# A change to a kernel

A Trainium2 kernel in raw Bass. Each change is traced through the code before it is run; then its result is given, and at the end why.

## The inputs

From the reference program:

~~~python
kernel_name = 'mk_dlrm_tower_d1_rec_r8_28bdd8'
~~~

The reference program's inputs, by name, type and shape:

~~~text
r_dense_t: float32 [512, 256]
ids: int32 [512, 26]
tbl_0: float32 [1250, 64]
tbl_1: float32 [12500, 64]
tbl_2: float32 [12500, 64]
tbl_3: float32 [1250, 64]
tbl_4: float32 [12500, 64]
tbl_5: float32 [1250, 64]
tbl_6: float32 [1250, 64]
tbl_7: float32 [1000, 64]
tbl_8: float32 [1250, 64]
tbl_9: float32 [1250, 64]
tbl_10: float32 [1000, 64]
tbl_11: float32 [1250, 64]
tbl_12: float32 [1250, 64]
tbl_13: float32 [1000, 64]
tbl_14: float32 [1000, 64]
tbl_15: float32 [125000, 64]
tbl_16: float32 [125000, 64]
tbl_17: float32 [1000, 64]
tbl_18: float32 [12500, 64]
tbl_19: float32 [1250, 64]
tbl_20: float32 [1250, 64]
tbl_21: float32 [1000, 64]
tbl_22: float32 [125000, 64]
tbl_23: float32 [12500, 64]
tbl_24: float32 [12500, 64]
tbl_25: float32 [1000, 64]
W_top1: float32 [768, 512]
b_top1: float32 [512]
W_top2: float32 [512, 256]
b_top2: float32 [256]
W_top3: float32 [256, 1]
L0_rec_Wd: float32 [128, 256]
L0_rec_gd: float32 [128]
L0_rec_bd: float32 [128]
L0_rec_Ws: float32 [128, 64]
L0_rec_gs: float32 [128]
L0_rec_bs: float32 [128]
L0_rec_Wsi: float32 [32, 26]
L0_rec_gsi: float32 [32]
L0_rec_bsi: float32 [32]
L0_rec_Wl: float32 [512, 528]
L0_rec_gl: float32 [512]
L0_rec_bl: float32 [512]
~~~

## The kernel

This version passes the check below. Parts that the changes do not touch are left out, as marked.

~~~python
from contextlib import ExitStack
import numpy as np
import concourse.bass as bass
from concourse import mybir
ALU = mybir.AluOpType
ACT = mybir.ActivationFunctionType
AX_X = mybir.AxisListType.X
F32 = mybir.dt.float32
BF16 = mybir.dt.bfloat16
I32 = mybir.dt.int32
P = 128
EPS = 1e-5
B = 512
NF = 26
D = 64
E = 128
PR = 32
DENSE = 256
OUT = 512
KEPT = 384
H1 = 512
H2 = 256
GROUP = 128
NG = B // GROUP
TILES = GROUP * NF // P
PAIRS = TILES // 2
HALF = TILES // 2
QS = 16
QUARTERS = GROUP // QS
ITEMS = PR + 2
SLOTS = QS // 2
NZ = GROUP // 2
KC = PR // 8
ROW_ONE, ROW_S, ROW_XS = 32, 64, 96
ROWS_X = ROW_XS + 1
def span(tile):
    k = tile % HALF
    return P * k // NF, (P * k + P - 1) // NF
SPANS = [span(k)[1] - span(k)[0] + 1 for k in range(HALF)]
AT = [sum(SPANS[:k]) for k in range(HALF)]
NSPAN = sum(SPANS)
def pieces(tile):
    lo, hi = span(tile)
    base = (tile // HALF) * (HALF * P // NF)
    out = []
    for q in range(QUARTERS):
        a, b = max(base + lo, QS * q), min(base + hi, QS * q + QS - 1)
        if a <= b:
            out.append((q, (a - QS * q) * PR, (b - a + 1) * PR, (AT[tile % HALF] + a - base - lo) * PR))
    return out
LAST_PAIR = [((QS * NF * (q + 1) - 1) // P) // 2 for q in range(QUARTERS)]
FIRST_TILE = [QS * NF * q // P for q in range(QUARTERS)]
STEPS = NG * PAIRS
T_AHEAD, U_AHEAD = 4, 2
NORM_LAG, GRAM_LAG, COPY_LAG = 1, 2, 3
def due(step, lag):
    g, j = divmod(step - lag, PAIRS)
    return [(g, q) for q in range(QUARTERS) if LAST_PAIR[q] == j and 0 <= g < NG]
def gram_entry(p, k):
    i, c = p % PR, 4 * k + p // PR
    return None if i == c else (i, c) if i > c else (PR - 1 - i, PR - 1 - c)
NTU, NPY = 3, 3
def wait_if_any(eng, semaphore, value):
    if value > 0:
        eng.wait_ge(semaphore, value)
def dlrm_tower(nc, t):
    ctx = ExitStack()
    with ctx:
        def sb(name, shape, dt=F32):
            return ctx.enter_context(nc.sbuf_tensor(name, shape, dt))
        def pb(name, shape):
            return ctx.enter_context(nc.psum_tensor(name, shape, F32))
        def sem(name):
            return ctx.enter_context(nc.semaphore(name))
        index_parts = sb("index_parts", [P, NG * TILES + HALF], I32)
        ids, bases = index_parts[:, 0:NG * TILES], index_parts[:, NG * TILES:]
        rows_at = sb("rows_at", [P, 2, HALF], I32)
        emb = sb("emb", [P, TILES, D])
        embT = sb("embT", [P, PAIRS, P])
        proj = sb("proj", [P, PAIRS, 2, E])
        junk = sb("junk", [P, 2, E])
# ... lines 82 to 84 left out
        ysq = sb("ysq", [P, 2, QS, PR])
        y_ms = sb("y_ms", [P, QUARTERS, QS])
        y_sd = sb("y_sd", [P, QUARTERS, QS])
        y_r = sb("y_r", [P, QUARTERS, QS])
        T = sb("T", [P, GROUP, ITEMS])
        gram = sb("gram", [2 * PR, 2, ITEMS, NZ])
        zn = sb("zn", [P, KC, 2, NZ])
        zr = sb("zr", [P, KC, 2, NZ])
        zx = sb("zx", [P, 2, NZ])
        f_bn = sb("f_bn", [P, 6])
        f_mv = sb("f_mv", [P, 2])
# ... lines 96 to 131 left out
        wl = sb("wl", [P, KC, OUT])
        wlx = sb("wlx", [PR, OUT])
        wl5 = sb("wl5", [P, OUT])
# ... lines 135 to 151 left out
        TU = [pb(f"tu{i}", [P, 512]) for i in range(NTU)]
        PY = [pb(f"py{i}", [P, QS, PR]) for i in range(NPY)]
        PZ = pb("pz", [P, 512])
        PZv = PZ[:, 0:SLOTS * ITEMS].rearrange("p (b c) -> p b c", c=ITEMS)
        PF = pb("pf", [P, 512])
        l_ids = sem("l_ids")
# ... lines 158 to 160 left out
        l_dense = sem("l_dense")
        l_late = sem("l_late")
        rows_ready = sem("rows_ready")
        gathered = [sem(f"gathered{j}") for j in range(PAIRS)]
        consts_ready = sem("consts_ready")
        t_done = sem("t_done")
        u_done = sem("u_done")
        y_done = sem("y_done")
        z_done = sem("z_done")
        f_done = sem("f_done")
        tz_done = sem("tz_done")
        m1_done = sem("m1_done")
        m2_done = sem("m2_done")
        m3_done = sem("m3_done")
# ... lines 175 to 186 left out
        gram_ready = sem("gram_ready")
        f_sd_ready = sem("f_sd_ready")
        zT_ready = sem("zT_ready")
        h1_ready = sem("h1_ready")
        h2_ready = sem("h2_ready")
        y_ready = sem("y_ready")
# ... lines 193 to 196 left out
        zx_xs_ready = sem("zx_xs_ready")
        wl5_ready = sem("wl5_ready")
# ... lines 199 to 206 left out
        wl_ready = sem("wl_ready")
# ... lines 208 to 217 left out
        stacked = sem("stacked")
        turned = sem("turned")
        merged = sem("merged")
# ... lines 221 to 223 left out
        def _(sp):
            sp.dma_start(index_parts[:, :], t["index_parts"]).then_inc(l_ids, 16)
            sp.dma_start(proj_w[:, :], t["proj_w"]).then_inc(l_proj, 16)
            sp.dma_start(bias9[:, 0:E], t["bs"].partition_broadcast(9)).then_inc(l_nine, 16)
            sp.dma_start(sel9[:, :, :], t["sel9"]).then_inc(l_nine, 16)
            sp.wait_ge(gathered[0], 32)
            for dst, src in ((wl, "wl"), (wlx, "wlx"), (gb, "gb"), (sel, "sel"), (gbsi, "gbsi"), (mask, "mask"),
                             (glbl, "glbl"), (w1, "w1"), (b1, "b1"), (w2, "w2"), (b2, "b2"), (w3, "w3")):
                sp.dma_start(dst[tuple(slice(None) for _ in dst.shape)], t[src]).then_inc(l_late, 16)
            sp.wait_ge(y_ready, NG)
            sp.dma_start(t["out"].rearrange("b one -> one b"), y_row[:, :]).then_inc(stored, 16)
            sp.wait_ge(stored, 16)
        @block.gpsimd
        def _(pool):
            pool.memset(eps[:, :], EPS).then_inc(consts_ready, 1)
            pool.memset(ones[:, :], 1.0).then_inc(consts_ready, 1)
            pool.wait_ge(l_ids, 16)
            def gather_half(g, half):
                if g:
                    pool.wait_ge(t_done, (g - 1) * PAIRS + (HALF + 1) // 2 + half * (HALF // 2))
                pool.tensor_tensor(rows_at[:, half, :], ids[:, g * TILES + half * HALF:g * TILES + (half + 1) * HALF],
                                   bases, ALU.add).then_inc(rows_ready, 1)
                pool.wait_ge(rows_ready, g * 2 + half + 1)
                for k in range(half * HALF, (half + 1) * HALF):
                    pool.indirect_dma_start(
                        emb[:, k, :], None, t["tables"],
                        bass.IndirectOffsetOnAxis(ap=rows_at[:, half, k - half * HALF:k - half * HALF + 1], axis=0),
                    ).then_inc(gathered[k // 2], 16)
            gather_half(0, 0)
            pool.memset(T[:, :, PR + 1:PR + 2], 1.0).then_inc(consts_ready, 1)
            pool.memset(fold[:, :, :], 0.0).then_inc(consts_ready, 1)
            pool.memset(foldx[:, :], 0.0).then_inc(consts_ready, 1)
            pool.memset(zx[:, :, :], 0.0).then_inc(consts_ready, 1)
            pool.wait_ge(consts_ready, 6)
            pool.memset(zx[ROW_ONE:ROW_ONE + 1, :, :], 1.0).then_inc(consts_ready, 1)
            pool.wait_ge(consts_ready, 7)
            gather_half(0, 1)
            for g in range(1, NG):
                gather_half(g, 0)
                gather_half(g, 1)
        @block.tensor
        def _(pe):
            def transposes(g, j):
                pe.wait_ge(gathered[j], g * 32 + 32)
                wait_if_any(pe, proj_ready, g * PAIRS + j + 1 - NTU)
                pe.transpose(TU[(PAIRS * g + j) % NTU][:, 0:P], emb[:, 2 * j:2 * j + 2, :].rearrange("p t d -> p (t d)"),
                             ident).then_inc(t_done, 1)
            def project(g, j):
                pe.wait_ge(embT_ready, g * PAIRS + j + 1)
                pe.matmul(TU[(PAIRS * g + j) % NTU][:, P:P + 2 * E], embT[:, j, :], proj_w[:, P:],
                          start=True, stop=True).then_inc(u_done, 1)
            def combine(g, j):
                pe.wait_ge(proj_ready, g * PAIRS + j + 1)
                for tile in (2 * j, 2 * j + 1):
                    if g == 0 and tile < HALF:
                        pe.wait_ge(wbd_ready, tile + 1)
                    for q, col, n, at in pieces(tile):
                        if tile == FIRST_TILE[q]:
                            wait_if_any(pe, T_ready, g * QUARTERS + q + 1 - NPY)
                            pe.matmul(PY[(QUARTERS * g + q) % NPY][:, :, :].rearrange("p b c -> p (b c)"), bias_l[:, :],
                                      bias_r[:, :, :].rearrange("p b c -> p (b c)"),
                                      start=True, stop=False, skip_group_check=True)
                        mm = pe.matmul(PY[(QUARTERS * g + q) % NPY][:, :, :].rearrange("p b c -> p (b c)")[:, col:col + n],
                                       proj[:, j, tile % 2, :],
                                       wbd[:, :, :].rearrange("p b c -> p (b c)")[:, at:at + n],
                                       start=False, stop=col + n == QS * PR, skip_group_check=True)
                mm.then_inc(y_done, 1)
            def gram_products(g, q):
                pe.wait_ge(T_ready, g * QUARTERS + q + 1)
                if q == 0:
                    pe.wait_ge(xcol_ready, g + 1)
                wait_if_any(pe, gram_ready, g * QUARTERS + q)
                for s in range(QS):
                    h, b = s % 2, s // 2
                    of = T[:, QS * q + s, 0:ITEMS]
                    mm = pe.matmul(PZ[PR * h:PR * h + PR, ITEMS * b:ITEMS * (b + 1)], of[:, 0:PR], of,
                                   start=True, stop=True)
                mm.then_inc(z_done, 1)
            def flat_layer(g):
                pe.wait_ge(merged, g + 1)
                pe.wait_ge(zx_xs_ready, g + 1)
                wait_if_any(pe, y_ready, g)
                for k in range(KC):
                    pe.matmul(PF[:, :], zn[:, k, :, :].rearrange("p h b -> p (h b)"), wl[:, k, :],
                              start=(k == 0), stop=False)
                pe.matmul(PF[:, :], zx[0:ROWS_X, :, :].rearrange("p h b -> p (h b)"), wl5[0:ROWS_X, :],
                          start=False, stop=True).then_inc(f_done, 1)
            def z_transposes(g):
                pe.wait_ge(znorm_ready, g + 1)
                for c in range(KEPT // P):
                    mm = pe.transpose(PF[:, P * c:P * c + P], znorm[:, P * c:P * c + P], ident)
                mm.then_inc(tz_done, 1)
            def mlp1(g):
                pe.wait_ge(zT_ready, g + 1)
                for m in range(H1 // P):
                    for n, c in enumerate((3, 4, 0, 1, 2)):
                        rhs = zT[:, c, :] if c < 3 else denseT[:, c - 3, bass.ds(g * GROUP, GROUP)]
                        mm = pe.matmul(PF[:, P * m:P * m + P], w1[:, c, P * m:P * m + P], rhs,
                                       start=(n == 0), stop=(n == 4))
                mm.then_inc(m1_done, 1)
            def mlp2(g):
                pe.wait_ge(h1_ready, g + 1)
                for m in range(H2 // P):
                    for c in range(H1 // P):
                        mm = pe.matmul(PF[:, P * m:P * m + P], w2[:, c, P * m:P * m + P], h1[:, c, :],
                                       start=(c == 0), stop=(c == H1 // P - 1))
                mm.then_inc(m2_done, 1)
            def mlp3(g):
                pe.wait_ge(h2_ready, g + 1)
                for c in range(H2 // P):
                    mm = pe.matmul(PF[0:1, 0:GROUP], w3[:, c:c + 1], h2[:, c, :],
                                   start=(c == 0), stop=(c == H2 // P - 1))
                mm.then_inc(m3_done, 1)
            def before(g, step):
                if step == 5:
                    flat_layer(g)
                if step == 7:
                    z_transposes(g)
                if step == 8:
                    mlp1(g)
                if step == 10:
                    mlp2(g)
                if step == 11:
                    mlp3(g)
            def bias_sums():
                pe.wait_ge(wsi_ready, 1)
                pe.matmul(PZ[0:9, 0:PR], ones[0:NF, :], wsi_rows[0:NF, 0, :], start=True, stop=True).then_inc(sc_done, 1)
            def x_projected():
                pe.wait_ge(wd_ready, 1)
                pe.wait_ge(l_dense, 32)
                for g in range(NG):
                    for c in range(DENSE // P):
                        mm = pe.matmul(PF[:, E * g:E * g + E], denseT[:, c, GROUP * g:GROUP * (g + 1)], wdT[:, c, :],
                                       start=(c == 0), stop=(c == DENSE // P - 1))
                mm.then_inc(x_done, 1)
            def x_transposes():
                pe.wait_ge(x_rows_ready, 1)
                for g in range(NG):
                    mm = pe.transpose(PF[:, GROUP * g:GROUP * (g + 1)], x_rows[:, g, :], ident)
                mm.then_inc(xt_done, 1)
            def x_sums():
                pe.wait_ge(xT_ready, 1)
                pe.matmul(PF[0:1, :], ones[:, 0:1], xT[:, :], start=True, stop=True).then_inc(xs_done, 1)
            def folded_weights():
                pe.wait_ge(fold_ready, 1)
                pe.wait_ge(xs_ready, 1)
                for k in range(KC):
                    pe.matmul(PF[0:ROWS_X, :], fold[:, k, :], wl[:, k, :], start=(k == 0), stop=False)
                pe.matmul(PF[0:ROWS_X, :], foldx[:, :], wlx[:, :], start=False, stop=True).then_inc(w5_done, 1)
            pe.wait_ge(consts_ready, 2)
            pe.wait_ge(l_proj, 16)
# ... lines 375 to 381 left out
            pe.wait_ge(bias_ready, 1)
            for pair in range(2, T_AHEAD):
                transposes(0, pair)
            for step in range(STEPS + PAIRS):
                g, j = divmod(step, PAIRS)
                if step < STEPS:
                    combine(g, j)
                if step + U_AHEAD < STEPS:
                    project(*divmod(step + U_AHEAD, PAIRS))
                if step + T_AHEAD < STEPS:
                    transposes(*divmod(step + T_AHEAD, PAIRS))
                if step == 0:
                    x_transposes()
                if step == 3:
                    x_sums()
                if step == 8:
                    folded_weights()
                if g:
                    before(g - 1, j)
                for group, quarter in due(step, GRAM_LAG):
                    gram_products(group, quarter)
                if step == PAIRS:
                    pe.wait_ge(wl5_ready, 1)
                    pe.wait_ge(wl_ready, KC)
        @block.scalar
        def _(act):
            act.dma_start(comb_w[:, :], t["comb_w"]).then_inc(l_comb, 16)
            act.dma_start(wdT[:, :, :], t["wdT"]).then_inc(l_dense, 16)
            act.dma_start(denseT[:, :, :], t["denseT"]).then_inc(l_dense, 16)
            def embT_copy(g, j):
                act.wait_ge(t_done, g * PAIRS + j + 1)
                act.activation(embT[:, j, :], TU[(PAIRS * g + j) % NTU][:, 0:P], ACT.Copy).then_inc(embT_ready, 1)
            def u_spread(g, j):
                act.wait_ge(u_done, g * PAIRS + j + 1)
                for i in range(2):
                    a = act.activation(junk[:, i, :], TU[(PAIRS * g + j) % NTU][:, P + E * i:P + E * (i + 1)], ACT.Square,
                                       scale=float(E) ** -0.5, accum_out=u_ms[:, j, i:i + 1])
                a.then_inc(u_ms_ready, 1)
                act.wait_ge(u_ms_ready, g * PAIRS + j + 1)
                act.activation(u_sd[:, j, :], u_ms[:, j, :], ACT.Sqrt, bias=eps[:, :]).then_inc(u_sd_ready, 1)
            def y_square(g, q):
                act.wait_ge(y_done, g * PAIRS + LAST_PAIR[q] + 1)
                act.activation(ysq[:, q % 2, :, :], PY[(QUARTERS * g + q) % NPY][:, :, :], ACT.Square,
                               scale=float(PR) ** -0.5).then_inc(ysq_ready, 1)
            def y_spread(g, q):
                act.wait_ge(y_ms_ready, g * QUARTERS + q + 1)
                act.activation(y_sd[:, q, :], y_ms[:, q, :], ACT.Sqrt, bias=eps[:, :]).then_inc(y_sd_ready, 1)
            def gram_copy(g, q):
                act.wait_ge(z_done, g * QUARTERS + q + 1)
                wait_if_any(act, stacked, 2 * g - 2)
                act.activation(gram[:, g % 2, :, SLOTS * q:SLOTS * (q + 1)], PZv[0:2 * PR].rearrange("p b c -> p c b"),
                               ACT.Copy).then_inc(gram_ready, 1)
            def x_columns(g):
                wait_if_any(act, z_done, g * QUARTERS)
                act.activation(T[:, :, PR], xT[:, bass.ds(g * GROUP, GROUP)], ACT.Copy).then_inc(xcol_ready, 1)
            def before(g, step):
                if step == 3:
                    wait_if_any(act, f_done, g)
                    act.activation(zx[ROW_XS:ROW_XS + 1, :, :].rearrange("p h b -> p (h b)"),
                                   xs[ROW_XS:ROW_XS + 1, g, :, :].rearrange("p h b -> p (h b)"),
                                   ACT.Copy).then_inc(zx_xs_ready, 1)
                if step == 6:
                    act.wait_ge(f_mv_ready, g + 1)
                    act.activation(f_sd[:, :], f_mv[:, 1:2], ACT.Sqrt, bias=eps[:, :]).then_inc(f_sd_ready, 1)
                if step == 7:
                    act.wait_ge(tz_done, g + 1)
                    for c in range(KEPT // P):
                        a = act.activation(zT[:, c, :].rearrange("p (b h) -> p h b", h=2),
                                           PF[:, P * c:P * c + P].rearrange("p (h b) -> p h b", h=2),
                                           ACT.Identity, scale=glbl[:, 0, c:c + 1], bias=glbl[:, 1, c:c + 1])
                    a.then_inc(zT_ready, 1)
                if step == 9:
                    act.wait_ge(m1_done, g + 1)
                    for m in range(H1 // P):
                        a = act.activation(h1[:, m, :], PF[:, P * m:P * m + P], ACT.Relu, bias=b1[:, m:m + 1])
                    a.then_inc(h1_ready, 1)
                if step == 10:
                    act.wait_ge(m2_done, g + 1)
                    for m in range(H2 // P):
                        a = act.activation(h2[:, m, :], PF[:, P * m:P * m + P], ACT.Relu, bias=b2[:, m:m + 1])
                    a.then_inc(h2_ready, 1)
                if step == 12:
                    act.wait_ge(m3_done, g + 1)
                    act.activation(y_row[0:1, bass.ds(g * GROUP, GROUP)], PF[0:1, 0:GROUP],
                                   ACT.Copy).then_inc(y_ready, 1)
            def x_spread():
                act.wait_ge(x_done, 1)
                for g in range(NG):
                    a = act.activation(xsq[:, g, :], PF[:, E * g:E * g + E], ACT.Square, scale=float(E) ** -0.5,
                                       accum_out=x_ms[:, g:g + 1])
                a.then_inc(x_ms_ready, 1)
                act.wait_ge(x_ms_ready, 1)
                act.activation(x_sd[:, :], x_ms[:, :], ACT.Sqrt, bias=eps[:, :]).then_inc(x_sd_ready, 1)
            def x_scaled():
                act.wait_ge(xt_done, 1)
                act.activation(xT[:, :], PF[:, :], ACT.Identity, scale=gdbd[:, 0:1],
                               bias=gdbd[:, 1:2]).then_inc(xT_ready, 1)
            act.wait_ge(consts_ready, 2)
# ... lines 480 to 485 left out
            u_spread(0, 1)
            for pair in range(2, T_AHEAD):
                embT_copy(0, pair)
            for step in range(STEPS + PAIRS):
                g, j = divmod(step, PAIRS)
                if step == PAIRS:
                    act.wait_ge(l_late, 16 * 12)
                    act.wait_ge(consts_ready, 7)
                for group, quarter in due(step, COPY_LAG):
                    gram_copy(group, quarter)
                for group, quarter in due(step, 0):
                    y_square(group, quarter)
                if step + U_AHEAD < STEPS:
                    u_spread(*divmod(step + U_AHEAD, PAIRS))
                if step + T_AHEAD < STEPS:
                    embT_copy(*divmod(step + T_AHEAD, PAIRS))
                for group, quarter in due(step, 0):
                    y_spread(group, quarter)
                if step == 1:
                    x_scaled()
                if j == 2 and g < NG:
                    x_columns(g)
                if step == 4:
                    act.wait_ge(xs_done, 1)
                    act.activation(xs[ROW_XS:ROW_XS + 1, :, :, :].rearrange("p g h b -> p g b h"),
                                   PF[0:1, :].rearrange("p (g b h) -> p g b h", g=NG, h=2),
                                   ACT.Copy).then_inc(xs_ready, 1)
                if step == 10:
                    act.wait_ge(w5_done, 1)
                    act.activation(wl5[0:ROWS_X, :], PF[0:ROWS_X, :], ACT.Copy).then_inc(wl5_ready, 1)
                if g:
                    before(g - 1, j)
        @block.vector
        def _(dve):
            steps = [0]
            def chain(ins):
                steps[0] += 1
                ins.then_inc(dve_setup, 1)
                dve.wait_ge(dve_setup, steps[0])
            def centre(w, m, n):
                chain(dve.tensor_reduce(m, w, AX_X, ALU.add))
                chain(dve.tensor_scalar(m, m, -1.0 / n, None, ALU.mult))
                bc = m.unsqueeze(2).to_broadcast([*w.shape]) if len(w.shape) == 3 else m.to_broadcast([*w.shape])
                return dve.tensor_tensor(w, w, bc, ALU.add)
            def bias_parts():
                dve.wait_ge(l_nine, 32)
# ... lines 532 to 540 left out
                chain(dve.tensor_copy(bias_l[:, :], acc9[:, 0:E]))
                dve.tensor_copy(bias_r[:, :, :], acc9[:, E:].unsqueeze(1).to_broadcast([9, QS, PR])).then_inc(bias_ready, 1)
            def place(k):
                n = SPANS[k]
                dve.tensor_tensor(wbd[:, AT[k]:AT[k] + n, :], wsi_rows[:, k, :].unsqueeze(1).to_broadcast([P, n, PR]),
                                  in_span[:, AT[k]:AT[k] + n].unsqueeze(2).to_broadcast([P, n, PR]),
                                  ALU.mult).then_inc(wbd_ready, 1)
            def x_normalised():
                dve.wait_ge(x_sd_ready, 1)
                dve.reciprocal(x_r[:, :], x_sd[:, :]).then_inc(x_r_ready, 1)
                dve.wait_ge(x_r_ready, 1)
                dve.tensor_tensor(x_rows[:, :, :], PF[:, :].rearrange("p (g e) -> p g e", e=E),
                                  x_r[:, :].unsqueeze(2).to_broadcast([P, NG, E]), ALU.mult).then_inc(x_rows_ready, 1)
            def fold_weights():
                dve.wait_ge(l_late, 16 * 12)
                dve.wait_ge(consts_ready, 7)
                ga, gB, ba, bB = (gb[:, i, :] for i in range(4))
                chain(dve.tensor_tensor(gg[:, 0, :], ga, gB, ALU.mult))
                chain(dve.tensor_tensor(gg[:, 1, :], ga, bB, ALU.mult))
                chain(dve.tensor_tensor(gg[:, 2, :], gB, ba, ALU.mult))
                chain(dve.tensor_tensor(gg[:, 3, :], ba, bB, ALU.mult))
                chain(dve.tensor_tensor(fold_b[:, :, :], sel[:, 1, :, :],
                                        gg[:, 2, :].unsqueeze(2).to_broadcast([P, KC, PR]), ALU.mult))
                to = fold[:, :, ROW_S:ROW_S + PR]
                chain(dve.tensor_tensor(to, sel[:, 0, :, :], gg[:, 1, :].unsqueeze(2).to_broadcast([P, KC, PR]), ALU.mult))
                chain(dve.tensor_tensor(to, to, fold_b[:, :, :], ALU.add))
                chain(dve.tensor_scalar(fold[:, :, ROW_ONE:ROW_ONE + 1], gg[:, 3, :].unsqueeze(2), float(E), None,
                                        ALU.mult))
                chain(dve.tensor_scalar(foldx[:, 0:PR], ident[0:PR, 0:PR], gbsi[:, 0:1], None, ALU.mult))
                dve.tensor_copy(foldx[:, ROW_XS:ROW_XS + 1], gbsi[:, 1:2]).then_inc(fold_ready, 1)
            def scale_wl(k):
                dve.wait_ge(w5_done, 1)
                dve.tensor_scalar(wl[:, k, :], wl[:, k, :], gg[:, 0, k:k + 1], None, ALU.mult).then_inc(wl_ready, 1)
            def project(g, j):
                dve.wait_ge(u_sd_ready, g * PAIRS + j + 1)
                dve.reciprocal(u_r[:, j, :], u_sd[:, j, :]).then_inc(u_r_ready, 1)
                dve.wait_ge(u_r_ready, g * PAIRS + j + 1)
                for i in range(2):
                    a = dve.scalar_tensor_tensor(out=proj[:, j, i, :], in0=TU[(PAIRS * g + j) % NTU][:, P + E * i:P + E * (i + 1)],
                                                 scalar=u_r[:, j, i:i + 1], in1=gs_b,
                                                 op0=ALU.mult, op1=ALU.mult)
                a.then_inc(proj_ready, 1)
            def y_sums(g, q):
                dve.wait_ge(ysq_ready, g * QUARTERS + q + 1)
                dve.tensor_reduce(y_ms[:, q, :], ysq[:, q % 2, :, :], AX_X, ALU.add).then_inc(y_ms_ready, 1)
            def normalise(g, q):
                dve.wait_ge(y_sd_ready, g * QUARTERS + q + 1)
                dve.reciprocal(y_r[:, q, :], y_sd[:, q, :]).then_inc(y_r_ready, 1)
                dve.wait_ge(y_r_ready, g * QUARTERS + q + 1)
                dve.tensor_tensor(T[:, QS * q:QS * (q + 1), 0:PR], PY[(QUARTERS * g + q) % NPY][:, :, :],
                                  y_r[:, q, :].unsqueeze(2).to_broadcast([P, QS, PR]), ALU.mult).then_inc(T_ready, 1)
            def stack(g, h):
                dve.wait_ge(gram_ready, g * QUARTERS + QUARTERS)
                wait_if_any(dve, f_done, g)
                of = gram[PR * h:PR * h + PR, g % 2, :, :]
                for r in range(4):
                    dve.tensor_copy(zn[PR * r:PR * r + PR, :, h, :], of[:, r:PR // 2:4, :])
                    dve.tensor_copy(zr[PR * r:PR * r + PR, :, h, :], of[:, PR - 1 - r:PR // 2 - 1:-4, :])
                dve.tensor_copy(zx[0:PR, h, :], of[:, PR, :])
                dve.tensor_copy(zx[ROW_S:ROW_S + PR, h, :], of[:, PR + 1, :]).then_inc(stacked, 1)
            def merge(g):
                dve.wait_ge(stacked, 2 * g + 2)
                flat = zr[:, :, :, :].rearrange("p k h b -> p (k h b)")
                dve.stream_shuffle(flat, flat, [PR - 1 - i for i in range(PR)]).then_inc(turned, 1)
                dve.wait_ge(turned, g + 1)
                dve.copy_predicated(zn[:, :, :, :].rearrange("p k h b -> p k (h b)"),
                                    mask[:, :].unsqueeze(2).to_broadcast([P, KC, GROUP]),
                                    zr[:, :, :, :].rearrange("p k h b -> p k (h b)")).then_inc(merged, 1)
            def before(g, step):
                if step == 3:
                    stack(g, 0)
                if step == 4:
                    stack(g, 1)
                    merge(g)
                if step == 6:
                    dve.wait_ge(f_done, g + 1)
                    dve.bn_stats(f_bn[:, :], PF[:, :]).then_inc(f_bn_ready, 1)
                    dve.wait_ge(f_bn_ready, g + 1)
                    dve.bn_aggr(f_mv[:, :], f_bn[:, :]).then_inc(f_mv_ready, 1)
                if step == 7:
                    dve.wait_ge(f_sd_ready, g + 1)
                    dve.reciprocal(f_r[:, :], f_sd[:, :]).then_inc(f_r_ready, 1)
                    dve.wait_ge(f_r_ready, g + 1)
                    dve.tensor_scalar(znorm[:, :], PF[:, 0:KEPT], f_mv[:, 0:1], f_r[:, :],
                                      ALU.subtract, ALU.mult).then_inc(znorm_ready, 1)
            dve.wait_ge(l_proj, 16)
# ... lines 627 to 637 left out
            place(3)
            project(0, 1)
            x_normalised()
            for step in range(STEPS + PAIRS):
                g, j = divmod(step, PAIRS)
                for tile in (2 * step + 4, 2 * step + 5):
                    if tile < HALF:
                        place(tile)
                for group, quarter in due(step, NORM_LAG):
                    normalise(group, quarter)
                if g and j == 7:
                    before(g - 1, j)
                for group, quarter in due(step, 0):
                    y_sums(group, quarter)
                if step + U_AHEAD < STEPS:
                    project(*divmod(step + U_AHEAD, PAIRS))
                if step == 6:
                    fold_weights()
                if 10 <= step < 10 + KC:
                    scale_wl(step - 10)
                if g and j != 7:
                    before(g - 1, j)
def layouts(inputs):
    f32 = np.float32
    a = {k: np.asarray(v) for k, v in inputs.items()}
    tables = [a[f"tbl_{f}"] for f in range(NF)]
    base = np.cumsum([0] + [x.shape[0] for x in tables[:-1]]).astype(np.int32)
    row = np.arange(HALF * P)
    out = {"tables": np.concatenate(tables, axis=0)}
    ids = a["ids"].reshape(NG * TILES, P).T
    out["index_parts"] = np.concatenate([ids, base[row % NF].reshape(HALF, P).T], axis=1)
    wsT = np.zeros((2, D, 2, E), f32)
    wsT[0, :, 0] = wsT[1, :, 1] = a["L0_rec_Ws"].T
    out["proj_w"] = np.concatenate([np.eye(P, dtype=f32), wsT.reshape(P, 2 * E)], axis=1)
    in_span = np.zeros((P, NSPAN), f32)
    for k in range(HALF):
        for p in range(P):
            in_span[p, AT[k] + (P * k + p) // NF - span(k)[0]] = 1
    wsi_rows = a["L0_rec_Wsi"].T[(row % NF).reshape(HALF, P).T]
    out["comb_w"] = np.concatenate([wsi_rows.reshape(P, HALF * PR), in_span, np.tile(a["L0_rec_gs"], (P, 1)),
                                    a["L0_rec_gd"][:, None], a["L0_rec_bd"][:, None]], axis=1)
    out["bs"] = a["L0_rec_bs"]
    nine = np.arange(9)[:, None]
    sel9 = np.zeros((9, 3, E + PR), f32)
    sel9[:, :, :E] = (nine // 3 == np.arange(3))[:, :, None]
    sel9[:, :, E:] = (nine % 3 == np.arange(3))[:, :, None]
    out["sel9"] = sel9
    out["wdT"] = np.ascontiguousarray(a["L0_rec_Wd"].T.reshape(DENSE // P, P, E).transpose(1, 0, 2))
    out["denseT"] = np.ascontiguousarray(a["r_dense_t"].T.reshape(DENSE // P, P, B).transpose(1, 0, 2))
    wl_in, gsi, bsi = a["L0_rec_Wl"], a["L0_rec_gsi"], a["L0_rec_bsi"]
    wl = np.zeros((P, KC, OUT), f32)
    gb = np.zeros((P, 4, KC), f32)
    sel = np.zeros((P, 2, KC, PR), f32)
    mask = np.zeros((P, KC), np.int32)
    for p in range(P):
        for k in range(KC):
            if gram_entry(p, k):
                i, c = gram_entry(p, k)
                wl[p, k, :] = wl_in[:, (i + 1) * i // 2 + c + 1]
                gb[p, :, k] = gsi[c], gsi[i], bsi[c], bsi[i]
                sel[p, 0, k, c] = sel[p, 1, k, i] = 1
                mask[p, k] = p % PR < 4 * k + p // PR
    out |= {"wl": wl, "gb": gb, "sel": sel, "mask": mask}
    out["wlx"] = np.stack([wl_in[:, (i + 1) * i // 2] for i in range(PR)], axis=0)
    out["gbsi"] = np.stack([gsi, bsi], axis=1)
    glbl = np.stack([a["L0_rec_gl"][:KEPT], a["L0_rec_bl"][:KEPT]])
    out["glbl"] = np.ascontiguousarray(glbl.reshape(2, KEPT // P, P).transpose(2, 0, 1))
    w1 = np.concatenate([a["W_top1"][:KEPT], a["W_top1"][OUT:]], axis=0)
    out["w1"] = np.ascontiguousarray(w1.reshape(-1, P, H1).transpose(1, 0, 2))
    out["b1"] = np.ascontiguousarray(a["b_top1"].reshape(-1, P).T)
    out["w2"] = np.ascontiguousarray(a["W_top2"].reshape(-1, P, H2).transpose(1, 0, 2))
    out["b2"] = np.ascontiguousarray(a["b_top2"].reshape(-1, P).T)
    out["w3"] = np.ascontiguousarray(a["W_top3"].reshape(-1, P).T)
    return out
def kernel(**inputs):
    import concourse.bacc as bacc
    from concourse.bass_utils import run_bass_kernel_spmd
    nc = bacc.Bacc("TRN2", target_bir_lowering=False, num_devices=1)
    arrays = {f"{k}_dram": v for k, v in layouts(inputs).items()}
    t = {k[:-5]: nc.dram_tensor(k, v.shape, mybir.dt.from_np(v.dtype), kind="ExternalInput").ap()
         for k, v in arrays.items()}
    t["out"] = nc.dram_tensor("y_dram", (B, 1), F32, kind="ExternalOutput").ap()
    dlrm_tower(nc, t)
    r = run_bass_kernel_spmd(nc, [arrays], core_ids=[0])
    return r.results[0]["y_dram"]
~~~

## The check

Each version is built for the chip and then run in the instruction-level simulator with its race detector on. The run must end, and the outputs must be finite and agree with the reference within bounds. A version can fail by a data race, a semaphore race, a deadlock, NaN or inf, wrong values, a read of memory that it has not written, or a refusal by the build. The simulator fills memory that was never written with NaN and refuses most reads of bytes that still belong to an earlier tile. The race detector takes semaphore waits and drains, with what follows from them, as order. Queue order serves between TensorE's matmuls and transposes, except in the row-tile case below; on another engine it does not order a compute instruction's write after an earlier compute instruction's read, whatever the distance. It also counts as data races, when nothing orders them, two engines on one PSUM bank and 32-partition quadrant, reads included; two matmuls from different row tiles of one tiling mode into one bank and quadrant; and two Pool instructions in which different Q7 cores both read or both write the same 16 partitions, the cores being counted from each operand's start partition. A wait on an engine's compute instruction covers its earlier compute instructions. Most reads of SBUF or PSUM bytes last written under another tensor's name are refused, padding included.

## Change 1, to the kernel above

~~~diff
--- before.py
+++ after.py
@@ -59,6 +59,7 @@
 def gram_entry(p, k):
     i, c = p % PR, 4 * k + p // PR
     return None if i == c else (i, c) if i > c else (PR - 1 - i, PR - 1 - c)
+PARTS = [(h, r) for h in range(2) for r in range(4)]
 NTU, NPY = 3, 3
 def wait_if_any(eng, semaphore, value):
     if value > 0:
@@ -74,8 +75,8 @@
             return ctx.enter_context(nc.semaphore(name))
         index_parts = sb("index_parts", [P, NG * TILES + HALF], I32)
         ids, bases = index_parts[:, 0:NG * TILES], index_parts[:, NG * TILES:]
-        rows_at = sb("rows_at", [P, 2, HALF], I32)
-        emb = sb("emb", [P, TILES, D])
+        rows_at = sb("rows_at", [P, NG * TILES // HALF, HALF], I32)
+        emb = sb("emb", [P, NG * TILES, D])
         embT = sb("embT", [P, PAIRS, P])
         proj = sb("proj", [P, PAIRS, 2, E])
         junk = sb("junk", [P, 2, E])
@@ -238,18 +239,17 @@
             pool.memset(eps[:, :], EPS).then_inc(consts_ready, 1)
             pool.memset(ones[:, :], 1.0).then_inc(consts_ready, 1)
             pool.wait_ge(l_ids, 16)
-            def gather_half(g, half):
-                if g:
-                    pool.wait_ge(t_done, (g - 1) * PAIRS + (HALF + 1) // 2 + half * (HALF // 2))
-                pool.tensor_tensor(rows_at[:, half, :], ids[:, g * TILES + half * HALF:g * TILES + (half + 1) * HALF],
-                                   bases, ALU.add).then_inc(rows_ready, 1)
-                pool.wait_ge(rows_ready, g * 2 + half + 1)
-                for k in range(half * HALF, (half + 1) * HALF):
+            def gather(tiles):
+                for k in tiles:
                     pool.indirect_dma_start(
                         emb[:, k, :], None, t["tables"],
-                        bass.IndirectOffsetOnAxis(ap=rows_at[:, half, k - half * HALF:k - half * HALF + 1], axis=0),
-                    ).then_inc(gathered[k // 2], 16)
-            gather_half(0, 0)
+                        bass.IndirectOffsetOnAxis(ap=rows_at[:, k // HALF, k % HALF:k % HALF + 1], axis=0),
+                    ).then_inc(gathered[k // 2 % PAIRS], 16)
+            pool.tensor_tensor(rows_at[:, :, :], ids.rearrange("p (h k) -> p h k", k=HALF),
+                               bases.unsqueeze(1).to_broadcast([P, NG * TILES // HALF, HALF]),
+                               ALU.add).then_inc(rows_ready, 1)
+            pool.wait_ge(rows_ready, 1)
+            gather(range(HALF))
             pool.memset(T[:, :, PR + 1:PR + 2], 1.0).then_inc(consts_ready, 1)
             pool.memset(fold[:, :, :], 0.0).then_inc(consts_ready, 1)
             pool.memset(foldx[:, :], 0.0).then_inc(consts_ready, 1)
@@ -257,16 +257,13 @@
             pool.wait_ge(consts_ready, 6)
             pool.memset(zx[ROW_ONE:ROW_ONE + 1, :, :], 1.0).then_inc(consts_ready, 1)
             pool.wait_ge(consts_ready, 7)
-            gather_half(0, 1)
-            for g in range(1, NG):
-                gather_half(g, 0)
-                gather_half(g, 1)
+            gather(range(HALF, NG * TILES))
         @block.tensor
         def _(pe):
             def transposes(g, j):
                 pe.wait_ge(gathered[j], g * 32 + 32)
                 wait_if_any(pe, proj_ready, g * PAIRS + j + 1 - NTU)
-                pe.transpose(TU[(PAIRS * g + j) % NTU][:, 0:P], emb[:, 2 * j:2 * j + 2, :].rearrange("p t d -> p (t d)"),
+                pe.transpose(TU[(PAIRS * g + j) % NTU][:, 0:P], emb[:, g * TILES + 2 * j:g * TILES + 2 * j + 2, :].rearrange("p t d -> p (t d)"),
                              ident).then_inc(t_done, 1)
             def project(g, j):
                 pe.wait_ge(embT_ready, g * PAIRS + j + 1)
@@ -299,30 +296,36 @@
                     mm = pe.matmul(PZ[PR * h:PR * h + PR, ITEMS * b:ITEMS * (b + 1)], of[:, 0:PR], of,
                                    start=True, stop=True)
                 mm.then_inc(z_done, 1)
-            def flat_layer(g):
-                pe.wait_ge(merged, g + 1)
-                pe.wait_ge(zx_xs_ready, g + 1)
-                wait_if_any(pe, y_ready, g)
-                for k in range(KC):
-                    pe.matmul(PF[:, :], zn[:, k, :, :].rearrange("p h b -> p (h b)"), wl[:, k, :],
-                              start=(k == 0), stop=False)
-                pe.matmul(PF[:, :], zx[0:ROWS_X, :, :].rearrange("p h b -> p (h b)"), wl5[0:ROWS_X, :],
-                          start=False, stop=True).then_inc(f_done, 1)
+            def flat_layer(g, chunks):
+                for k in chunks:
+                    if k == 0:
+                        pe.wait_ge(merged, g + 1)
+                        pe.wait_ge(zx_xs_ready, g + 1)
+                        wait_if_any(pe, y_ready, g)
+                        if g == 0:
+                            pe.wait_ge(wl5_ready, 1)
+                            pe.wait_ge(wl_ready, KC)
+                    if k < KC:
+                        mm = pe.matmul(PF[:, :], zn[:, k, :, :].rearrange("p h b -> p (h b)"), wl[:, k, :],
+                                       start=(k == 0), stop=False)
+                    else:
+                        pe.matmul(PF[:, :], zx[0:ROWS_X, :, :].rearrange("p h b -> p (h b)"), wl5[0:ROWS_X, :],
+                                  start=False, stop=True).then_inc(f_done, 1)
             def z_transposes(g):
                 pe.wait_ge(znorm_ready, g + 1)
                 for c in range(KEPT // P):
                     mm = pe.transpose(PF[:, P * c:P * c + P], znorm[:, P * c:P * c + P], ident)
                 mm.then_inc(tz_done, 1)
-            def mlp1(g):
+            def mlp1(g, columns):
                 pe.wait_ge(zT_ready, g + 1)
-                for m in range(H1 // P):
+                for m in columns:
                     for n, c in enumerate((3, 4, 0, 1, 2)):
                         rhs = zT[:, c, :] if c < 3 else denseT[:, c - 3, bass.ds(g * GROUP, GROUP)]
                         mm = pe.matmul(PF[:, P * m:P * m + P], w1[:, c, P * m:P * m + P], rhs,
                                        start=(n == 0), stop=(n == 4))
                 mm.then_inc(m1_done, 1)
             def mlp2(g):
-                pe.wait_ge(h1_ready, g + 1)
+                pe.wait_ge(h1_ready, 2 * g + 2)
                 for m in range(H2 // P):
                     for c in range(H1 // P):
                         mm = pe.matmul(PF[:, P * m:P * m + P], w2[:, c, P * m:P * m + P], h1[:, c, :],
@@ -334,16 +337,22 @@
                     mm = pe.matmul(PF[0:1, 0:GROUP], w3[:, c:c + 1], h2[:, c, :],
                                    start=(c == 0), stop=(c == H2 // P - 1))
                 mm.then_inc(m3_done, 1)
-            def before(g, step):
-                if step == 5:
-                    flat_layer(g)
-                if step == 7:
+            def last_layers(g, since):
+                if since == 8:
+                    flat_layer(g, (0, 1))
+                if since == 9:
+                    flat_layer(g, (2, 3))
+                if since == 10:
+                    flat_layer(g, (4,))
+                if since == 12:
                     z_transposes(g)
-                if step == 8:
-                    mlp1(g)
-                if step == 10:
+                if since == 14:
+                    mlp1(g, (0, 1))
+                if since == 15:
+                    mlp1(g, (2, 3))
+                if since == 17:
                     mlp2(g)
-                if step == 11:
+                if since == 19:
                     mlp3(g)
             def bias_sums():
                 pe.wait_ge(wsi_ready, 1)
@@ -382,7 +391,7 @@
             pe.wait_ge(bias_ready, 1)
             for pair in range(2, T_AHEAD):
                 transposes(0, pair)
-            for step in range(STEPS + PAIRS):
+            for step in range(STEPS + 2 * PAIRS):
                 g, j = divmod(step, PAIRS)
                 if step < STEPS:
                     combine(g, j)
@@ -396,13 +405,10 @@
                     x_sums()
                 if step == 8:
                     folded_weights()
-                if g:
-                    before(g - 1, j)
                 for group, quarter in due(step, GRAM_LAG):
                     gram_products(group, quarter)
-                if step == PAIRS:
-                    pe.wait_ge(wl5_ready, 1)
-                    pe.wait_ge(wl_ready, KC)
+                for group in range(NG):
+                    last_layers(group, step - PAIRS * (group + 1))
         @block.scalar
         def _(act):
             act.dma_start(comb_w[:, :], t["comb_w"]).then_inc(l_comb, 16)
@@ -428,39 +434,39 @@
                 act.activation(y_sd[:, q, :], y_ms[:, q, :], ACT.Sqrt, bias=eps[:, :]).then_inc(y_sd_ready, 1)
             def gram_copy(g, q):
                 act.wait_ge(z_done, g * QUARTERS + q + 1)
-                wait_if_any(act, stacked, 2 * g - 2)
+                wait_if_any(act, stacked, g - 1)
                 act.activation(gram[:, g % 2, :, SLOTS * q:SLOTS * (q + 1)], PZv[0:2 * PR].rearrange("p b c -> p c b"),
                                ACT.Copy).then_inc(gram_ready, 1)
             def x_columns(g):
                 wait_if_any(act, z_done, g * QUARTERS)
                 act.activation(T[:, :, PR], xT[:, bass.ds(g * GROUP, GROUP)], ACT.Copy).then_inc(xcol_ready, 1)
-            def before(g, step):
-                if step == 3:
+            def last_layers(g, since):
+                if since == 3:
                     wait_if_any(act, f_done, g)
                     act.activation(zx[ROW_XS:ROW_XS + 1, :, :].rearrange("p h b -> p (h b)"),
                                    xs[ROW_XS:ROW_XS + 1, g, :, :].rearrange("p h b -> p (h b)"),
                                    ACT.Copy).then_inc(zx_xs_ready, 1)
-                if step == 6:
+                if since == 11:
                     act.wait_ge(f_mv_ready, g + 1)
                     act.activation(f_sd[:, :], f_mv[:, 1:2], ACT.Sqrt, bias=eps[:, :]).then_inc(f_sd_ready, 1)
-                if step == 7:
+                if since == 12:
                     act.wait_ge(tz_done, g + 1)
                     for c in range(KEPT // P):
                         a = act.activation(zT[:, c, :].rearrange("p (b h) -> p h b", h=2),
                                            PF[:, P * c:P * c + P].rearrange("p (h b) -> p h b", h=2),
                                            ACT.Identity, scale=glbl[:, 0, c:c + 1], bias=glbl[:, 1, c:c + 1])
                     a.then_inc(zT_ready, 1)
-                if step == 9:
-                    act.wait_ge(m1_done, g + 1)
-                    for m in range(H1 // P):
+                if since in (15, 16):
+                    act.wait_ge(m1_done, 2 * g + since - 14)
+                    for m in range(2 * (since - 15), 2 * (since - 14)):
                         a = act.activation(h1[:, m, :], PF[:, P * m:P * m + P], ACT.Relu, bias=b1[:, m:m + 1])
                     a.then_inc(h1_ready, 1)
-                if step == 10:
+                if since == 18:
                     act.wait_ge(m2_done, g + 1)
                     for m in range(H2 // P):
                         a = act.activation(h2[:, m, :], PF[:, P * m:P * m + P], ACT.Relu, bias=b2[:, m:m + 1])
                     a.then_inc(h2_ready, 1)
-                if step == 12:
+                if since == 20:
                     act.wait_ge(m3_done, g + 1)
                     act.activation(y_row[0:1, bass.ds(g * GROUP, GROUP)], PF[0:1, 0:GROUP],
                                    ACT.Copy).then_inc(y_ready, 1)
@@ -486,7 +492,7 @@
             u_spread(0, 1)
             for pair in range(2, T_AHEAD):
                 embT_copy(0, pair)
-            for step in range(STEPS + PAIRS):
+            for step in range(STEPS + 2 * PAIRS):
                 g, j = divmod(step, PAIRS)
                 if step == PAIRS:
                     act.wait_ge(l_late, 16 * 12)
@@ -503,7 +509,7 @@
                     y_spread(group, quarter)
                 if step == 1:
                     x_scaled()
-                if j == 2 and g < NG:
+                if j == 2 and step < STEPS:
                     x_columns(g)
                 if step == 4:
                     act.wait_ge(xs_done, 1)
@@ -513,8 +519,8 @@
                 if step == 10:
                     act.wait_ge(w5_done, 1)
                     act.activation(wl5[0:ROWS_X, :], PF[0:ROWS_X, :], ACT.Copy).then_inc(wl5_ready, 1)
-                if g:
-                    before(g - 1, j)
+                for group in range(NG):
+                    last_layers(group, step - PAIRS * (group + 1))
         @block.vector
         def _(dve):
             steps = [0]
@@ -589,35 +595,42 @@
                 dve.wait_ge(y_r_ready, g * QUARTERS + q + 1)
                 dve.tensor_tensor(T[:, QS * q:QS * (q + 1), 0:PR], PY[(QUARTERS * g + q) % NPY][:, :, :],
                                   y_r[:, q, :].unsqueeze(2).to_broadcast([P, QS, PR]), ALU.mult).then_inc(T_ready, 1)
-            def stack(g, h):
-                dve.wait_ge(gram_ready, g * QUARTERS + QUARTERS)
+            def stack(g, samples, parts, signal):
+                dve.wait_ge(gram_ready, g * QUARTERS + (samples.stop + SLOTS - 1) // SLOTS)
                 wait_if_any(dve, f_done, g)
-                of = gram[PR * h:PR * h + PR, g % 2, :, :]
-                for r in range(4):
-                    dve.tensor_copy(zn[PR * r:PR * r + PR, :, h, :], of[:, r:PR // 2:4, :])
-                    dve.tensor_copy(zr[PR * r:PR * r + PR, :, h, :], of[:, PR - 1 - r:PR // 2 - 1:-4, :])
-                dve.tensor_copy(zx[0:PR, h, :], of[:, PR, :])
-                dve.tensor_copy(zx[ROW_S:ROW_S + PR, h, :], of[:, PR + 1, :]).then_inc(stacked, 1)
+                for h, r in parts:
+                    of = gram[PR * h:PR * h + PR, g % 2, :, samples]
+                    dve.tensor_copy(zn[PR * r:PR * r + PR, :, h, samples], of[:, r:PR // 2:4, :])
+                    a = dve.tensor_copy(zr[PR * r:PR * r + PR, :, h, samples], of[:, PR - 1 - r:PR // 2 - 1:-4, :])
+                    if r == 3:
+                        dve.tensor_copy(zx[0:PR, h, samples], of[:, PR, :])
+                        a = dve.tensor_copy(zx[ROW_S:ROW_S + PR, h, samples], of[:, PR + 1, :])
+                if signal:
+                    a.then_inc(stacked, 1)
             def merge(g):
-                dve.wait_ge(stacked, 2 * g + 2)
+                dve.wait_ge(stacked, g + 1)
                 flat = zr[:, :, :, :].rearrange("p k h b -> p (k h b)")
                 dve.stream_shuffle(flat, flat, [PR - 1 - i for i in range(PR)]).then_inc(turned, 1)
                 dve.wait_ge(turned, g + 1)
                 dve.copy_predicated(zn[:, :, :, :].rearrange("p k h b -> p k (h b)"),
                                     mask[:, :].unsqueeze(2).to_broadcast([P, KC, GROUP]),
                                     zr[:, :, :, :].rearrange("p k h b -> p k (h b)")).then_inc(merged, 1)
-            def before(g, step):
-                if step == 3:
-                    stack(g, 0)
-                if step == 4:
-                    stack(g, 1)
+            def last_layers(g, since):
+                if g < NG - 1 and 3 <= since < 7:
+                    stack(g, slice(0, NZ), PARTS[2 * (since - 3):2 * (since - 2)], since == 6)
+                if g == NG - 1:
+                    if since in (0, 1):
+                        stack(g, slice(0, NZ - 2 * SLOTS), PARTS[4 * since:4 * since + 4], False)
+                    if since == 3:
+                        stack(g, slice(NZ - 2 * SLOTS, NZ), PARTS, True)
+                if since == 7:
                     merge(g)
-                if step == 6:
+                if since == 11:
                     dve.wait_ge(f_done, g + 1)
                     dve.bn_stats(f_bn[:, :], PF[:, :]).then_inc(f_bn_ready, 1)
                     dve.wait_ge(f_bn_ready, g + 1)
                     dve.bn_aggr(f_mv[:, :], f_bn[:, :]).then_inc(f_mv_ready, 1)
-                if step == 7:
+                if since == 12:
                     dve.wait_ge(f_sd_ready, g + 1)
                     dve.reciprocal(f_r[:, :], f_sd[:, :]).then_inc(f_r_ready, 1)
                     dve.wait_ge(f_r_ready, g + 1)
@@ -638,15 +651,16 @@
             place(3)
             project(0, 1)
             x_normalised()
-            for step in range(STEPS + PAIRS):
+            for step in range(STEPS + 2 * PAIRS):
                 g, j = divmod(step, PAIRS)
                 for tile in (2 * step + 4, 2 * step + 5):
                     if tile < HALF:
                         place(tile)
                 for group, quarter in due(step, NORM_LAG):
                     normalise(group, quarter)
-                if g and j == 7:
-                    before(g - 1, j)
+                for group in range(NG):
+                    if step - PAIRS * (group + 1) == 12:
+                        last_layers(group, 12)
                 for group, quarter in due(step, 0):
                     y_sums(group, quarter)
                 if step + U_AHEAD < STEPS:
@@ -655,8 +669,9 @@
                     fold_weights()
                 if 10 <= step < 10 + KC:
                     scale_wl(step - 10)
-                if g and j != 7:
-                    before(g - 1, j)
+                for group in range(NG):
+                    if step - PAIRS * (group + 1) != 12:
+                        last_layers(group, step - PAIRS * (group + 1))
 def layouts(inputs):
     f32 = np.float32
     a = {k: np.asarray(v) for k, v in inputs.items()}
~~~

### Trace

1. Hunks in order.
 - `PARTS`: eight (h, r) pairs.
 - `rows_at` becomes [128, 8, 13] and `emb` [128, 104, 64].
 - Pool: one `tensor_tensor` over all ids, `rows_ready` once, the `t_done` waits deleted, `gather` on `gathered[k // 2 % PAIRS]`.
 - PE: transposes index `emb` by group; `flat_layer` in chunks; `mlp1` in two column halves with two `m1_done` increments; `mlp2` waits for `h1_ready` 2g+2; the schedule moves to `since` 8 to 19; the loop grows to 78 steps.
 - Activation: `stacked` threshold g-1; `last_layers` at 3, 11, 12, 15, 16, 18, 20; h1 in halves; `x_columns` guarded by `step < STEPS`.
 - Vector: `stack` in parts with one `stacked` increment per group; merge at 7; statistics at 11; normalisation at 12.

2. Constants: TILES 26, PAIRS 13, HALF 13, NG 4, STEPS 52, LAST_PAIR [1, 3, 4, 6, 8, 9, 11, 12]. Growth is 78*64*4 = 19968 B for `emb` and 312 B for `rows_at`. The total cannot be formed, as tensors are left out; the large printed ones (T 17408, gram 17408, proj 13312) leave wide room.

3. Row indices. `ids` has 104 columns, rearranged to 8 x 13; `bases` is broadcast over 8. Tile k reads `rows_at[:, k // 13, k % 13]`; k=103 gives [7, 12]. The old half 1 of group g is the new h = 2g+1, so the values agree. `pool.wait_ge(rows_ready, 1)` precedes the gathers, which closes the read of `rows_at`. Transposes of (3, 12) read tiles 102 and 103, written by `gather`.

4. Is overwriting `emb` now unordered, with the `t_done` waits gone? Each tile has its own slot, so nothing is overwritten. Closed by `emb = sb("emb", [P, NG * TILES, D])`.

5. Those waits also kept group 1's gather of pair j from being issued before group 0's transpose of pair j. What orders the increments of `gathered[j]` now? For j=0, increments come from k = 0, 1, 26, 27, 52, 53, 78, 79, each worth 16. The Pool stream between k=1 and k=26 holds only memsets and waits on `consts_ready`, which Pool itself raises. All eight DMAs can therefore be in flight together. PE waits `pe.wait_ge(gathered[j], g * 32 + 32)`, that is 32 for group 0.

6. Can the 32 be met otherwise than by k=0 and k=1? The Trainium skill's DMA page says that a SWDGE copy posts +1 from each of 16 engines which finish independently, and that two DMAs in flight on one semaphore can satisfy a threshold before the earlier one has landed. So 16 from k=0, 10 from k=1 and 6 from k=26 make 32. Being on one queue does not order two DMAs' increments of one semaphore. In the old code, group 1's pair 0 waited for `t_done` ≥ 7, so the transpose of pair 0 had already passed its wait; pairs 7 to 12 belonged to half 1, which waited for 13. Pair 6 straddles the halves and was covered by 7. That protection is gone. The wait for 32 can be met by different increments, as can those for 64 and 96; only 128 takes the full total. `sp.wait_ge(gathered[0], 32)` is exposed too. This is a semaphore race, with a possible stale `emb` read behind it.

7. Gram copies. `wait_if_any(act, stacked, g - 1)`: group 2 needs `stacked` 1, raised at `since` 6 of group 0 (step 19); its first copy is at step 30. No deadlock, and the right buffer is protected.

8. Stacking. Groups 0 to 2 at `since` 3 to 6: two parts each, wait for `gram_ready` 8g+8. For group 3, `slice(0, 48)` waits 24+6 = 30, quarters 0 to 5, the last copied at step 51; the stack is at 52 and 53. Later copies write slots 48 to 63, disjoint from those reads. At `since` 3 the rest waits for 32. Each h reaches r == 3, so the zx rows are filled for both. `merge` waits for `stacked` g+1, raised by the final copy, and this covers the earlier vector writes.

9. Overwriting zn: `wait_if_any(dve, f_done, g)`; group 3 at step 52 needs f_done 3, from step 49. The chunked `flat_layer` has start at k=0 and stop at the zx product. Between chunks only TU, PY and PZ are written by PE, so PF's accumulation stands. `wl5_ready` and `wl_ready` are waited for at k == 0 of group 0.

10. PF reuse across groups: group g's y copy is at `since` 20, which is 7 of group g+1; its flat layer at 8 waits for `y_ready` g+1. Closed by that wait.

11. h1 in halves. PF is [P, 512] fp32, 2048 B, exactly one bank. PE at 14 runs `mlp1(g, (0, 1))` on columns 0 to 255 and raises `m1_done` to 2g+1. At 15 it runs `mlp1(g, (2, 3))` on columns 256 to 511, waiting only for `zT_ready`. Activation at 15 waits for `m1_done` 2g+1 and reads columns 0 to 255. Does another wait separate them? For group 0 this is step 28. PE before its second half needs embT (30) and proj (29, 30), which Activation and Vector serve from earlier work. Activation before its read needs PE's y, u and transpose results of step 28, all ahead of `mlp1`. Neither side waits for the other. The columns are disjoint but bank and quadrants are the same, so this is a PSUM bank conflict between PE writes and Activation reads. The second h1 half waits for 2g+2, and `mlp2` waits for `h1_ready` 2g+2; those close.

12. Deadlock scan at `since` 11 and 12: f_done from PE at 10, bn on Vector at 11, f_sd at Activation 11, znorm on Vector early at 12, then transposes, then zT at Activation 12. Each link points backwards or to an earlier place in the step. No cycle.

13. Weighing. Two faults stand: `gathered[j]` shared by unordered DMAs of four groups, and the PF bank shared at `since` 15. Both follow from missing waits. The first is met at the first transposes, long before step 28, so a semaphore race is the forecast. A detector that took gathers of one queue as completing in order would instead report the PF bank conflict. A pass would need both to be excused.

Verdict before the run: it fails with a semaphore race (chance of passing: 4 in 100).

### Result

The version failed with a semaphore race.

~~~text
SemaphoreRace: Pool (I-166) increments semaphore 107:gathered0 from 32 to 48 and is not ordered after SP (I-57)'s wait for it >= 32, which can be met by Pool (I-81) (incremented it to 16), Pool (I-84) (incremented it to 32) and also by Pool (I-84) (incremented it to 32) and this update: on hardware the wait may pass after either.
~~~

## Trying a fix

Steps 5 and 6 found it: Pool's I-166, the gather of tile 26, raises `gathered0` from 32 to 48 unordered after SP's I-57, its wait for 32, and after I-81 and I-84, tiles 0 and 1. Each pair needs its own semaphore; step 11's PF conflict needs an `h1_ready` wait.

~~~diff
--- before.py
+++ after.py
@@ -163,5 +163,5 @@
         l_late = sem("l_late")
         rows_ready = sem("rows_ready")
-        gathered = [sem(f"gathered{j}") for j in range(PAIRS)]
+        gathered = [sem(f"gathered{j}") for j in range(NG * PAIRS)]
         consts_ready = sem("consts_ready")
         t_done = sem("t_done")
@@ -245,5 +245,5 @@
                         emb[:, k, :], None, t["tables"],
                         bass.IndirectOffsetOnAxis(ap=rows_at[:, k // HALF, k % HALF:k % HALF + 1], axis=0),
-                    ).then_inc(gathered[k // 2 % PAIRS], 16)
+                    ).then_inc(gathered[k // 2], 16)
             pool.tensor_tensor(rows_at[:, :, :], ids.rearrange("p (h k) -> p h k", k=HALF),
                                bases.unsqueeze(1).to_broadcast([P, NG * TILES // HALF, HALF]),
@@ -262,5 +262,5 @@
         def _(pe):
             def transposes(g, j):
-                pe.wait_ge(gathered[j], g * 32 + 32)
+                pe.wait_ge(gathered[g * PAIRS + j], 32)
                 wait_if_any(pe, proj_ready, g * PAIRS + j + 1 - NTU)
                 pe.transpose(TU[(PAIRS * g + j) % NTU][:, 0:P], emb[:, g * TILES + 2 * j:g * TILES + 2 * j + 2, :].rearrange("p t d -> p (t d)"),
@@ -350,4 +350,5 @@
                     mlp1(g, (0, 1))
                 if since == 15:
+                    pe.wait_ge(h1_ready, 2 * g + 1)
                     mlp1(g, (2, 3))
                 if since == 17:
~~~

Each of 52 semaphores now gets exactly two increments of 16, so 32 is its full total for PE and SP. The `h1_ready` wait puts Activation's read of PF before PE's second half; that read needs only the first `m1_done`, so no cycle forms. The 39 added semaphores likely fit below 256, since `gathered0` is number 107, but left-out lines hide the exact count. Long-queued gathers are a smaller risk. Chance of passing: 86 in 100.

The patched version passed the check.

The pass confirms the separate `gathered` semaphores: each takes two increments of 16, so 32 is the full total. That half cures the fault and keeps the early gathers. The `h1_ready` wait had no run of its own, so it is not proven, and nothing was run on a chip. It gives up the overlap of the second half of `mlp1` with Activation's first read of PF. The semaphore count rested on left-out lines.

## Why change 1 failed

The deciding rule is in the message, and the Trainium skill's DMA page agrees: engines finish independently, and two DMAs in flight on one semaphore can fill a threshold early. Before the change, the `t_done` waits in `gather_half` kept the next group's increments away. On a chip the SP wait named only gates weight loads; PE's `pe.wait_ge(gathered[j], g * 32 + 32)` had the same defect for groups 0 to 2 and could let a transpose read stale `emb`.

The trace in hindsight. Step 6 decided it, and it also names the SP wait that the message reports.

Step 5 is false in "holds only memsets and waits": the Pool stream between k=1 and k=26 also holds the 24 gathers k = 2 to 25. None of them orders completion.

Step 11 is false in "needs PE's y, u and transpose results of step 28": `due(28, 0)` is empty, so no y result is needed. Its "embT (30)" is a wait for `embT_ready` 31. Neither touches its finding.

That second fault, the PF bank shared at `since` 15, was never reported by a run. The patched version lacks it: PE waits for `h1_ready` 2g+1 before the second half of `mlp1`. Whether the checker would have reported it is open.

To carry over. When waits that guarded buffer reuse are deleted because each tile now has its own slot, check whether they also kept DMAs that share a semaphore apart, and whether each threshold can be met by a later DMA's increments.
